# A change to a kernel

A Trainium2 kernel in raw Bass. Each change is traced through the code before it is run; then its result is given, and at the end why.

## The inputs

From the reference program:

~~~python
kernel_name = 'mk_gps_d1_gnn_r8_ba4b7d'
~~~

The reference program's inputs, by name, type and shape:

~~~text
x: float32 [3750, 512]
src: int32 [60000]
dst: int32 [60000]
L0_gnn_mask_idx: int32 [375]
L0_gnn_enc_mask_token: float32 [1, 512]
L0_gnn_W1: float32 [512, 512]
L0_gnn_b1: float32 [512]
L0_gnn_g1: float32 [512]
L0_gnn_beta1: float32 [512]
L0_gnn_W2: float32 [512, 128]
L0_gnn_b2: float32 [128]
L0_gnn_W_e2d: float32 [128, 128]
L0_gnn_W3: float32 [128, 512]
L0_gnn_b3: float32 [512]
L0_gnn_g2: float32 [512]
L0_gnn_beta2: float32 [512]
L0_gnn_W4: float32 [512, 512]
L0_gnn_b4: float32 [512]
L0_mix_qkv_w: float32 [1536, 512]
L0_mix_qkv_b: float32 [1536]
L0_mix_out_w: float32 [512, 512]
L0_mix_out_b: float32 [512]
L0_mix_ln_gamma: float32 [512]
L0_mix_ln_beta: float32 [512]
L0_ffn_Ws: float32 [512, 8]
L0_ffn_bs: float32 [8]
L0_ffn_W1: float32 [8, 512, 256]
L0_ffn_b1: float32 [8, 256]
L0_ffn_W2: float32 [8, 256, 512]
L0_ffn_b2: float32 [8, 512]
~~~

## The kernel

This version passes the check below. Parts that the changes do not touch are left out, as marked.

~~~python
import concourse.bass as bass
from concourse import mybir
from contextlib import ExitStack
F32 = mybir.dt.float32
I32 = mybir.dt.int32
BF16 = mybir.dt.bfloat16
F16 = mybir.dt.float16
ALU = mybir.AluOpType
ACT = mybir.ActivationFunctionType
AX = mybir.AxisListType
P = 128
N = 3750
NT = (N + P - 1) // P
NP = NT * P
D = 512
C = D // P
# ... lines 17 to 21 left out
HD = 64
XE = 8
FF = 256
FC = FF // P
EPS = 1e-5
# ... lines 27 to 39 left out
CREDIT = 2
RND = 6
NR = NT // RND
# ... lines 43 to 48 stand in the diff
                  ("b3", C), ("g2", C), ("beta2", C), ("ffn_b1", XE * FC)):
    COLS[_name] = (sum(w for _, w in COLS.values()), _w)
NCOLS = sum(w for _, w in COLS.values())
# ... lines 52 to 55 left out
class Order:
    def __init__(self, eng, sem):
        self.eng, self.sem, self.base, self.k = eng, sem, 0, 0
    def then(self, ins):
        ins.then_inc(self.sem, 1)
        self.k += 1
        self.eng.wait_ge(self.sem, self.base + self.k)
    def enter(self, i, per_turn):
        self.saved = (self.base, self.k, per_turn)
        self.base, self.k = self.base + self.k + i * per_turn, 0
    def leave(self, turns):
        assert self.k == self.saved[2], (self.k, self.saved[2])
        self.base, self.k = self.saved[0], self.saved[1] + turns * self.saved[2]
class Memory:
    def __init__(self, nc, ctx, tag):
        self.nc, self.ctx, self.tag, self.taken = nc, ctx, tag, []
    def sb(self, name, shape, dt=F32):
        return self.ctx.enter_context(self.nc.sbuf_tensor(f"{self.tag}_{name}", shape, dt))
    def bank(self, name, dt=F32, banks=1):
        return self.ctx.enter_context(self.nc.psum_tensor(f"{self.tag}_{name}_ps", [P, 512 * banks], dt))
    def sem(self, name):
        self.taken.append(self.nc.alloc_semaphore(f"{self.tag}_{name}"))
        return self.taken[-1]
    def end_phase(self):
        self.nc.clear_and_free_semaphores(self.taken)
        self.nc.all_engine_barrier()
    def sems(self, name, n):
        return [self.sem(f"{name}{i}") for i in range(n)]
class Kept:
    def __init__(self, m):
        self.ident = m.sb("ident", [P, P])
        self.ident16 = m.sb("ident16", [P, P], F16)
        self.ones_row = m.sb("ones_row", [1, P])
        self.zero16 = m.sb("zero16", [P, P], F16)
        self.zero32 = m.sb("zero32", [P, P])
        self.nhalf = m.sb("nhalf", [P, 1])
        self.cols = m.sb("cols", [P, NCOLS])
        self.rows = m.sb("rows", [1, NROWS])
# ... lines 94 to 100 left out
    def col(self, name, j=0, w=1):
        o = COLS[name][0]
        return self.cols[:, o + j:o + j + w]
    def row(self, name, a=0, b=None):
        o, w = ROWS[name]
        return self.rows[:, o + a:o + (w if b is None else b)]
def power_of_two_scale(v, order, k, bound, tmp_i, tmp_f):
    order.then(v.tensor_scalar(tmp_f[:, 0:1], bound, 1e-30, 1e30, ALU.max, ALU.min))
    order.then(v.tensor_scalar(tmp_i[:, 0:1], tmp_f[:, 0:1].bitcast(I32), 23, None,
                               ALU.arith_shift_right))
    v.tensor_scalar(tmp_i[:, 1:2], tmp_i[:, 0:1], -1.0, 268.0, ALU.mult, ALU.add)
    order.then(v.tensor_scalar(tmp_i[:, 2:3], tmp_i[:, 0:1], 14.0, None, ALU.subtract))
    order.then(v.tensor_scalar(k.h_scale[:, :].bitcast(I32), tmp_i[:, 1:3], 23, None,
# ... lines 114 to 120 stand in the diff
        parts_i = m.sb("parts_i", [P, 4, BC, P], I32)
        parts = m.sb("parts", [P, 4, BC, P])
        span = m.sb("span", [P, 3, BC, P])
# ... lines 124 to 126 left out
        tri = m.sb("tri", [P, P])
# ... lines 128 to 143 left out
        degn = m.sb("degn", [P, NT])
        ones32 = m.sb("ones32", [P, P])
        diag = m.sb("diag", [P, NT, P])
# ... lines 147 to 152 stand in the diff
        edges_in, params_in = m.sem("edges_in"), m.sem("params_in")
        pads_set, fills, consts = m.sem("pads_set"), m.sem("fills"), m.sem("consts")
        v_order, a_order = m.sem("v_order"), m.sem("a_order")
# ... lines 156 to 159 left out
        hot_ready, hot_used = m.sem("hot_ready"), m.sem("hot_used")
        pass_sum, pass_copied = m.sem("pass_sum"), m.sem("pass_copied")
        deg_sum, deg_copied = m.sem("deg_sum"), m.sem("deg_copied")
        strip_out = m.sems("strip_out", 2)
        degn_ready, pow_ready, diag_ready = m.sem("degn_ready"), m.sem("pow_ready"), m.sem("diag_ready")
        dinvb_sum, dinvb_copied = m.sem("dinvb_sum"), m.sem("dinvb_copied")
        with nc.Block() as block:
# ... lines 167 to 179 left out
            def build_pass(pe, s, w):
# ... lines 181 to 191 left out
                with pe.Fori(g0, g1) as g:
                    for j in range(GRP):
                        pe.wait_ge(hot_ready, GRP * g + j + 1)
# ... lines 195 to 202 left out
            def copy_strip(a, s, u, stored):
                a.wait_ge(strip_out[u], stored)
                for w in range(STG):
                    a.wait_ge(pass_sum, s * STG + w + 1)
                    a.activation(strip[u][:, :, w * SUB:(w + 1) * SUB],
                                 acc[w % 2][:, 0:KB].rearrange("p (k d) -> p k d", d=SUB),
                                 ACT.Copy).then_inc(pass_copied, 1)
                a.wait_ge(deg_sum, s + 1)
                a.activation(deg[:, bass.ds(s * SW, SW)], deg_ps[:, 0:SW], ACT.Copy).then_inc(deg_copied, 1)
            @block.sync
            def _(sp):
# ... lines 214 to 220 left out
                    sp.dma_start(raw[r:r + 1, i, BC - 1, 0:ETAIL], a[EROWS * P:E]
                                 .rearrange("(r p) -> r p", r=1)).then_inc(edges_in, 16)
                sp.dma_start(mraw[:, :], mask_idx).then_inc(params_in, 16)
# ... lines 224 to 240 stand in the diff
                g.memset(k.valid[:, :], 1.0).then_inc(fills, 1)
                g.memset(k.ones_row[:, :], 1.0).then_inc(fills, 1)
                g.memset(k.zero16[:, :], 0.0).then_inc(fills, 1)
                g.memset(k.zero32[:, :], 0.0).then_inc(fills, 1)
                g.memset(k.nhalf[:, :], -0.5).then_inc(fills, 1)
                g.memset(ones16[:, :], 1.0).then_inc(fills, 1)
                g.memset(ones32[:, :], 1.0).then_inc(fills, 1)
                g.wait_ge(fills, 10)
                for t in (k.ident, k.ident16):
                    g.affine_select(out=t[:, :], in_=t[:, :], compare_op=ALU.is_equal, fill=0.0, base=0,
                                    pattern=[[-1, P]], channel_multiplier=1).then_inc(consts, 1)
                g.affine_select(out=tri[:, :], in_=tri[:, :], compare_op=ALU.is_gt, fill=0.0, base=0,
                                pattern=[[1, P]], channel_multiplier=-1).then_inc(consts, 1)
                g.affine_select(out=k.valid[:, :], in_=k.valid[:, :], compare_op=ALU.is_gt, fill=0.0,
                                base=N, pattern=[[-P, NT]], channel_multiplier=-1).then_inc(consts, 1)
                for t, pat, base, cm in ((iota16[:, :], [[1, KB]], 0, 0), (pass_base[:, :], [[KB, P]], 0, 0),
                                         (iota_pass[:, :], [[1, P]], 0, 0), (iota_block[:, :], [[P, BC]], 1, 1)):
                    g.iota(t, pat, base=base, channel_multiplier=cm,
                           allow_small_or_imprecise_dtypes=True).then_inc(consts, 1)
                g.wait_ge(degn_ready, 1)
                g.tensor_tensor(k.dinv[:, :], degn[:, :], k.nhalf[:, 0:1].to_broadcast([P, NT]),
                                ALU.pow).then_inc(pow_ready, 1)
            @block.vector
            def _(v):
# ... lines 265 to 275 left out
                v.tensor_tensor(parts[:, 3], parts[:, 3], parts_i[:, 2], ALU.add).then_inc(keys_ready, 1)
# ... lines 277 to 382 left out
            def _(a):
                a.sem_inc(pass_copied, CREDIT)
                with a.Fori(0, NSTRIP - 2, 2) as s:
                    for u in range(2):
                        copy_strip(a, s + u, u, 8 * s)
                copy_strip(a, NSTRIP - 1, 0, 8 * (NSTRIP - 1))
# ... lines 389 to 403 left out
        st = m.sb("st", [P, 2, 6])
        ag = m.sb("ag", [P, 2, 2])
        ve = m.sb("ve", [P, 2])
        rstd = m.sb("rstd", [P, 2])
        turn, q_ps, k_ps, v_ps = m.bank("turn"), m.bank("q"), m.bank("k"), m.bank("v")
        kv_ps, ks_ps = m.bank("kv"), m.bank("ks")
        w_in, v_order, v_steps = m.sem("w_in"), m.sem("v_order"), m.sem("v_steps")
        x_in, x_used = m.sems("x_in", 2), m.sem("x_used")
        var_ready, rstd_ready = m.sem("var_ready"), m.sem("rstd_ready")
        xm_ready, turned, xmT_ready = m.sem("xm_ready"), m.sem("turned"), m.sem("xmT_ready")
        qkv_sum, exp_ready, v_ready = m.sem("qkv_sum"), m.sem("exp_ready"), m.sem("v_ready")
# ... lines 415 to 535 left out
    W = 2 * P
# ... lines 537 to 551 left out
        y_ps = [m.bank(f"y{u}") for u in range(2)]
        w_in, sel_ready, v_order = m.sem("w_in"), m.sem("sel_ready"), m.sem("v_order")
        fills, hsel_ready = m.sem("fills"), m.sem("hsel_ready")
        o_sum, r_sum, rn_ready, rnb_ready, oT_ready = (m.sem(n_) for n_ in ("o_sum", "r_sum", "rn_ready", "rnb_ready", "oT_ready"))
        y_sum, y_read = m.sem("y_sum"), m.sem("y_read")
# ... lines 557 to 638 left out
RING = 6
# ... lines 640 to 660 left out
        last = pe.matmul(acc[j][:, 0:2], k.zero16[:, :], k.zero16[:, 0:2], start=False, stop=True, skip_group_check=True)
# ... lines 662 to 670 left out
        turn, u_ps = m.bank("turn"), m.bank("u")
        w_in, ring_in, ring_used = m.sem("w_in"), m.sems("ring_in", RING), m.sem("ring_used")
        round_sum, pn_ready, turned, pT_ready = m.sem("round_sum"), m.sem("pn_ready"), m.sem("turned"), m.sem("pT_ready")
# ... lines 674 to 676 left out
            def _(sp):
                sp.dma_start(w[:, :, :], w1.rearrange("(c p) n -> p c n", p=P)).then_inc(w_in, 16)
                load_strips(sp, graph_d, ring, ring_in, ring_used, 0)
# ... lines 680 to 696 left out
            def _(a):
                with a.Fori(0, NT // 2) as i:
                    for u in range(2):
                        a.wait_ge(turned, 2 * i + u + 1)
                        a.wait_ge(u_sum, 2 * i)
                        a.activation(pT[u][:, :, :], turn[:, :].rearrange("p (c n) -> p c n", c=C), ACT.Copy).then_inc(pT_ready, 1)
# ... lines 703 to 727 left out
        st = m.sb("st", [P, C, NG, 6])
        ag = m.sb("ag", [P, C, 2])
        ve, rs, sc, sh = (m.sb(n_, [P, C]) for n_ in ("ve", "rs", "sc", "sh"))
        v_order, var_ready, rstd_ready, coef_ready, done = (m.sem(n_) for n_ in ("v_order", "var_ready", "rstd_ready", "coef_ready", "done"))
# ... lines 732 to 751 left out
            def _(g):
                g.wait_ge(var_ready, 1)
                g.tensor_tensor(rs[:, :], ve[:, :], k.nhalf[:, 0:1].to_broadcast([P, C]), ALU.pow).then_inc(rstd_ready, 1)
            @block.scalar
            def _(a):
                a.wait_ge(coef_ready, 1)
                for c in range(2, C):
                    a.activation(uT[:, c, :], uT[:, c, :], ACT.Relu, scale=sc[:, c:c + 1], bias=sh[:, c:c + 1]).then_inc(done, 1)
                a.wait_ge(done, 2)
# ... lines 761 to 768 left out
        w_in, q_sum, q_read, v_order = m.sem("w_in"), m.sem("q_sum"), m.sem("q_read"), m.sem("v_order")
        with nc.Block() as block:
            @block.sync
            def _(sp):
                sp.dma_start(w[:, :, :], weight.rearrange("(c p) n -> p c n", p=P)).then_inc(w_in, 16)
# ... lines 774 to 818 left out
            def _(sp):
                with sp.Fori(0, NT // NRING) as i:
                    for u in range(NRING):
                        sp.wait_ge(ring_used, i * NRING + u + 1)
                        sp.dma_start(ring[u][:, :], graph_d[bass.ds(i * NRING + u, 1), :, :]
                                     .rearrange("k p d -> (k p) d")).then_inc(ring_in[u], 16)
# ... lines 825 to 841 left out
            def _(v):
                v.wait_ge(z_sum, 1)
                for g in range(NG):
                    c = slice(g * GW, (g + 1) * GW)
                    v.tensor_tensor(zT[:, 0, c], acc[g][:, 0:GW], k.dinv_b[:, c], ALU.mult).then_inc(z_ready, 1)
                v.wait_ge(z_ready, NG)
            @block.scalar
            def _(a):
                if bias is not None:
                    for g in range(NG):
                        c = slice(g * GW, (g + 1) * GW)
                        a.wait_ge(z_ready, g + 1)
                        a.activation(zT[:, 0, c], zT[:, 0, c], ACT.Identity, bias=k.col(bias)).then_inc(done, 1)
                    a.wait_ge(done, NG)
        m.end_phase()
def widen(nc, k, rT, w3, uT):
    with ExitStack() as ctx:
# ... lines 859 to 861 left out
        w_in, u_sum, u_read = m.sem("w_in"), m.sem("u_sum"), m.sem("u_read")
        with nc.Block() as block:
            @block.sync
            def _(sp):
                sp.dma_start(w[:, :], w3).then_inc(w_in, 16)
            @block.tensor
            def _(pe):
                pe.wait_ge(w_in, 16)
                for n in range(C * NG):
                    c, g = divmod(n, NG)
                    if n >= 4:
                        pe.wait_ge(u_read, n - 3)
                    pe.matmul(ps[n % 4][:, 0:GW], w[:, c * P:(c + 1) * P], rT[:, 0, g * GW:(g + 1) * GW], start=True, stop=True).then_inc(u_sum, 1)
            @block.scalar
            def _(a):
                for n in range(C * NG):
                    c, g = divmod(n, NG)
                    a.wait_ge(u_sum, n + 1)
                    a.activation(uT[:, c, g * GW:(g + 1) * GW], ps[n % 4][:, 0:GW], ACT.Identity, bias=k.col("b3", c)).then_inc(u_read, 1)
                a.wait_ge(u_read, C * NG)
        m.end_phase()
def last_features(nc, k, hT, w4, G):
    with ExitStack() as ctx:
        m = Memory(nc, ctx, "feat4")
        w = m.sb("w", [P, C, D])
        top = m.sb("top", [P, NT])
# ... lines 888 to 892 left out
        w_in, g_sum, g_read, top_ready, top_turned, tops_ready, top_sum, v_order = (m.sem(n_) for n_ in (
# ... lines 894 to 897 left out
        with nc.Block() as block:
            @block.sync
            def _(sp):
                sp.dma_start(w[:, :, :], w4.rearrange("(c p) n -> p c n", p=P)).then_inc(w_in, 16)
            @block.tensor
            def _(pe):
# ... lines 904 to 911 left out
                pe.transpose(t_ps[0:1, 0:P], topm[:, 0:1], k.ident[:, :]).then_inc(top_turned, 1)
                pe.wait_ge(tops_ready, 1)
                pe.matmul(t_ps[:, 256:257], k.ones_row[:, :], topm[0:1, 1:2], start=True, stop=True).then_inc(top_sum, 1)
            @block.vector
            def _(v):
                o = Order(v, v_order)
                with v.Fori(0, NT // 2) as i:
                    for u in range(2):
# ... lines 920 to 922 left out
                        v.tensor_scalar(g, g_ps[u][:, :], k.dinv[:, bass.ds(t, 1)], None, ALU.mult).then_inc(g_read, 1)
# ... lines 924 to 926 left out
                v.tensor_reduce(topm[:, 0:1], top[:, :], AX.X, ALU.max).then_inc(top_ready, 1)
                v.wait_ge(top_turned, 1)
                v.tensor_reduce(topm[0:1, 1:2], t_ps[0:1, 0:P], AX.X, ALU.max).then_inc(tops_ready, 1)
                v.wait_ge(top_sum, 1)
                power_of_two_scale(v, o, k, t_ps[:, 256:257], tmp_i, tmp_f)
                with v.Fori(0, NT // 2) as i:
                    o.enter(i, 2)
                    for u in range(2):
                        t = 2 * i + u
                        g = Gf[:, bass.ds(t, 1), :, :].rearrange("p t h n -> p (t h n)")
                        o.then(v.tensor_scalar(hf[u][:, :], g, k.h_scale[:, 0:1], None, ALU.mult))
                        v.tensor_copy(G[:, bass.ds(t, 1), 0, :], hf[u][:, :]).then_inc(hf_ready, 1)
                        v.wait_ge(hf_ready, t + 1)
                        v.tensor_tensor(G[:, bass.ds(t, 1), 1, :], hf[u][:, :], G[:, bass.ds(t, 1), 0, :], ALU.subtract).then_inc(lo_ready, 1)
# ... lines 941 to 947 stand in the diff
        mix = [m.sb(f"mix{u}", [P, D]) for u in range(2)]
        acc = [m.bank(f"acc{j}") for j in range(RND)]
        ring_in, ring_used = m.sems("ring_in", RING), m.sem("ring_used")
        mix_in, round_sum, x2_ready = m.sems("mix_in", 2), m.sem("round_sum"), m.sem("x2_ready")
        with nc.Block() as block:
            @block.sync
            def _(sp):
                load_strips(sp, graph_d, ring, ring_in, ring_used, 0)
            @block.scalar
            def _(a):
                with a.Fori(0, NT // 2) as i:
                    for u in range(2):
                        a.wait_ge(x2_ready, 2 * i)
                        a.dma_start(mix[u][:, :], mix_d[bass.ds((2 * i + u) * P, P), :]).then_inc(mix_in[u], 16)
            @block.vector
            def _(v):
                with v.Fori(0, NR) as r:
                    v.wait_ge(round_sum, r + 1)
                    for j in range(RND):
                        n = r * RND + j
# ... lines 968 to 973 stand in the diff
                pe.sem_inc(ring_used, RING)
                with pe.Fori(0, NR) as r:
# ... lines 976 to 1143 stand in the diff
            with ExitStack() as s2:
                kvs = Memory(nc, s2, "s2").sb("kvs", [P, D + C])
                norm_and_qkv(nc, k, a["x"], a["token"], a["wqkvT"], H, uT, kvs, res_d)
# ... lines 1147 to 1149 left out
            with ExitStack() as s2:
                zT = Memory(nc, s2, "s4").sb("zT", [P, 1, NP])
                narrow_features(nc, k, uT, C, a["w2"], HQ, None, "feat2")
                narrow_propagation(nc, k, graph_d, HQ, zT, "b2", "conv2")
                narrow_features(nc, k, zT, 1, a["weT"], HQ, k.kept, "feat3")
                narrow_propagation(nc, k, graph_d, HQ, zT, None, "conv3")
# ... lines 1156 to 1163 stand in the diff
    n = {k.replace("L0_", ""): np.asarray(v) for k, v in a.items()}
    def by_partition(v):
        return v.reshape(-1, P).T
# ... lines 1167 to 1169 left out
    rows = {"qkv_b": n["mix_qkv_b"], "out_b": n["mix_out_b"], "b4": n["gnn_b4"], "ffn_bs": n["ffn_bs"]}
    x = np.zeros((NP, D), f)
    x[:N] = n["x"]
    return {
# ... lines 1174 to 1177 left out
        "rows": np.concatenate([rows[r] for r in ROWS]).reshape(1, -1),
        "wqkvT": np.ascontiguousarray(n["mix_qkv_w"].T), "woT": np.ascontiguousarray(n["mix_out_w"].T),
        "w1": n["gnn_W1"], "w2": n["gnn_W2"], "weT": np.ascontiguousarray(n["gnn_W_e2d"].T),
# ... lines 1181 to 1187 stand in the diff
    from concourse import mybir as _mybir
    from concourse.bass_utils import run_bass_kernel_spmd as _run
    nc = _bacc.Bacc("TRN2", target_bir_lowering=False, num_devices=1)
# ... lines 1191 to 1197 left out
~~~

## The check

Each version is built for the chip and then run in the instruction-level simulator with its race detector on. The run must end, and the outputs must be finite and agree with the reference within bounds. A version can fail by a data race, a semaphore race, a deadlock, NaN or inf, wrong values, a read of memory that it has not written, or a refusal by the build. The simulator fills memory that was never written with NaN and refuses most reads of bytes that still belong to an earlier tile. The race detector takes semaphore waits and drains, with what follows from them, as order. Queue order serves between TensorE's matmuls and transposes, except in the row-tile case below; on another engine it does not order a compute instruction's write after an earlier compute instruction's read, whatever the distance. It also counts as data races, when nothing orders them, two engines on one PSUM bank and 32-partition quadrant, reads included; two matmuls from different row tiles of one tiling mode into one bank and quadrant; and two Pool instructions in which different Q7 cores both read or both write the same 16 partitions, the cores being counted from each operand's start partition. A wait on an engine's compute instruction covers its earlier compute instructions. Most reads of SBUF or PSUM bytes last written under another tensor's name are refused, padding included.

## Change 1, to the kernel above

~~~diff
--- before.py
+++ after.py
@@ -43,6 +43,10 @@
 RW = RND * P
 NG = 8
 GW = NP // NG
+STILES = 38
+assert STILES >= NT + XE - 1 and STILES % 2 == 0
+XB = 3
+YB = 6
 Q3 = 3
 COLS = {}
 for _name, _w in (("mix_gamma", C), ("mix_beta", C), ("b1", C), ("g1", C), ("beta1", C), ("b2", 1),
@@ -114,7 +118,7 @@
                                ALU.arith_shift_left))
     v.tensor_scalar(k.dsc[:, 0, :], k.dinv[:, :], k.h_scale[:, 0:1], None, ALU.mult)
     order.then(v.tensor_scalar(k.dsc[:, 1, :], k.dinv[:, :], k.h_scale[:, 1:2], None, ALU.mult))
-def build_graph(nc, k, src, dst, mask_idx, token, cols, rows, graph_d):
+def build_graph(nc, k, src, dst, mask_idx, token, cols, rows, graph_d, xs_d):
     with ExitStack() as ctx:
         m = Memory(nc, ctx, "build")
         raw = m.sb("raw", [P, 2, BC, P], I32)
@@ -147,6 +151,8 @@
         tok = m.sb("tok", [P, D])
         tmp_i = m.sb("tmp_i", [P, 4], I32)
         tmp_f = m.sb("tmp_f", [P, 4])
+        zeros = m.sb("zeros", [P, D])
+        zeros_set, zeros_out = m.sem("zeros_set"), m.sem("zeros_out")
         acc = [m.bank(f"acc{u}", banks=2) for u in range(2)]
         turn = [m.bank(f"turn{u}") for u in range(3)]
         deg_ps = m.bank("deg_ps")
@@ -224,17 +230,22 @@
                 sp.dma_start(tok[:, :], token).then_inc(params_in, 16)
                 sp.dma_start(k.cols[:, :], cols).then_inc(params_in, 16)
                 sp.dma_start(k.rows[:, :], rows).then_inc(params_in, 16)
+                sp.wait_ge(zeros_set, 1)
+                sp.dma_start(xs_d.rearrange("(t p) n -> p t n", p=P), zeros[:, :].rearrange("p (a n) -> p a n", a=1)
+                             .to_broadcast([P, STILES + 1, D])).then_inc(zeros_out, 16)
                 with sp.Fori(0, NSTRIP - 2, 2) as i:
                     for u in range(2):
                         store_strip(sp, i + u, u)
                 store_strip(sp, NSTRIP - 1, 0)
                 sp.wait_ge(params_in, 64)
+                sp.wait_ge(zeros_out, 16)
                 sp.wait_ge(strip_out[0], 16 * 8)
                 sp.wait_ge(strip_out[1], 16 * 7)
             @block.gpsimd
             def _(g):
                 g.memset(raw[:, 0, :, :], 0).then_inc(pads_set, 1)
                 g.memset(raw[:, 1, :, :], NP + 2 * SUB).then_inc(pads_set, 1)
+                g.memset(zeros[:, :], 0.0).then_inc(zeros_set, 1)
                 g.memset(k.ident[:, :], 1.0).then_inc(fills, 1)
                 g.memset(k.ident16[:, :], 1.0).then_inc(fills, 1)
                 g.memset(tri[:, :], 1.0).then_inc(fills, 1)
@@ -941,7 +952,7 @@
                     o.leave(NT // 2)
                 v.wait_ge(lo_ready, NT)
         m.end_phase()
-def last_convolution(nc, k, graph_d, H, mix_d, x2):
+def last_convolution(nc, k, graph_d, H, mix_d, x2, x2_stats):
     with ExitStack() as ctx:
         m = Memory(nc, ctx, "conv4")
         ring = [m.sb(f"ring{u}", [P, RW], F16) for u in range(RING)]
@@ -968,6 +979,8 @@
                         v.wait_ge(mix_in[j % 2], 16 * (r * (RND // 2) + j // 2 + 1))
                         v.scalar_tensor_tensor(x2[:, bass.ds(n, 1), :], acc[j][:, :], k.dsc[:, 1, bass.ds(n, 1)],
                                                mix[j % 2][:, :], ALU.mult, ALU.add).then_inc(x2_ready, 1)
+                        v.wait_ge(x2_ready, n + 1)
+                        v.bn_stats(x2_stats[:, bass.ds(n, 1), :].rearrange("p a s -> p (a s)"), x2[:, bass.ds(n, 1), :].rearrange("p a n -> p (a n)"))
                 v.wait_ge(x2_ready, NT)
             @block.tensor
             def _(pe):
@@ -976,168 +989,309 @@
                     pe.wait_ge(x2_ready, r * RND)
                     sum_strips(pe, k, r, H, ring, ring_in, ring_used, acc).then_inc(round_sum, 1)
         m.end_phase()
-def experts(nc, k, x2, ws, w1, w2, b2, out):
-    W = 2 * P
+def route(nc, k, r, ws, x2, x2_stats, xs_d):
     with ExitStack() as ctx:
-        m = Memory(nc, ctx, "moe")
-        w1s = m.sb("w1", [P, C, XE * FF])
-        w2s = m.sb("w2", [P, XE * FC, D])
+        m = Memory(nc, ctx, "route")
         wss = m.sb("ws", [P, C, XE])
-        b2s = m.sb("b2", [XE, D])
         rank = m.sb("rank", [P, XE])
-        xt = [m.sb(f"xt{u}", [P, D]) for u in range(2)]
-        xtT = m.sb("xtT", [P, C, W])
-        hT = [m.sb(f"hT{u}", [P, FC, W]) for u in range(2)]
-        y = [m.sb(f"y{u}", [P, D]) for u in range(2)]
-        st, ag, ve, rs = m.sb("st", [P, 6]), m.sb("ag", [P, 2, 2]), m.sb("ve", [P, 2]), m.sb("rs", [P, 2])
-        lg = m.sb("lg", [P, 2, 4, XE])
-        one = m.sb("one", [P, 2, 8])
-        coT = m.sb("coT", [XE, W])
-        turn, misc = m.bank("turn"), m.bank("misc")
-        h_ps, y_ps = [m.bank(f"h{u}") for u in range(2)], [m.bank(f"y{u}") for u in range(4)]
-        w_in, rank_ready, v_order, v_steps = m.sem("w_in"), m.sem("rank_ready"), m.sem("v_order"), m.sem("v_steps")
-        var_ready, rstd_ready, xt_ready, turned, xtT_ready = (m.sem(n_) for n_ in ("var_ready", "rstd_ready", "xt_ready", "turned", "xtT_ready"))
-        logits, nmax_ready, exp_ready, coef_ready, coef_turned, coT_ready = (m.sem(n_) for n_ in (
-            "logits", "nmax_ready", "exp_ready", "coef_ready", "coef_turned", "coT_ready"))
-        h_sum, h_ready, y_sum, y_read, out_done = m.sem("h_sum"), m.sem("h_ready"), m.sem("y_sum"), m.sem("y_read"), m.sems("out_done", 2)
+        tri = m.sb("tri", [P, P])
+        ones = m.sb("ones", [P, P])
+        not_first = m.sb("not_first", [P, XE, NT])
+        iota_tile = m.sb("iota_tile", [1, STILES])
+        xt = [m.sb(f"xt{u}", [P, D]) for u in range(XB)]
+        xtT = [m.sb(f"xtT{u}", [P, C, P]) for u in range(XB)]
+        ag, ve = m.sb("ag", [P, NT, 2]), m.sb("ve", [P, NT])
+        rs = m.sb("rs", [P, NT])
+        top, total, first = (m.sb(n_, [P, NT]) for n_ in ("top", "total", "first"))
+        below, expd, hot_r, hot, spot = (m.sb(n_, [P, NT, XE]) for n_ in ("below", "expd", "hot_r", "hot", "spot"))
+        in_tile, upto = m.sb("in_tile", [P, XE, NT]), m.sb("upto", [P, XE, NT])
+        tiles_i = m.sb("tiles_i", [P, 2, XE], I32)
+        tiles, ends, base = (m.sb(n_, [P, XE]) for n_ in ("tiles", "ends", "base"))
+        spot_f = m.sb("spot_f", [P, NT])
+        past = m.sb("past", [1, STILES, XE])
+        of_tile = m.sb("of_tile", [1, STILES])
+        turn = [m.bank(f"turn{u}") for u in range(XB)]
+        lg_ps, rk_ps, tot_ps = m.bank("lg"), m.bank("rk"), m.bank("tot")
+        w_in, fills, consts, v_order = m.sem("w_in"), m.sem("fills"), m.sem("consts"), m.sem("v_order")
+        var_ready, rstd_ready, xt_ready, turned, xtT_ready, logits = (m.sem(n_) for n_ in (
+            "var_ready", "rstd_ready", "xt_ready", "turned", "xtT_ready", "logits"))
+        below_ready, exp_ready, hot_ready, ranks = (m.sem(n_) for n_ in ("below_ready", "exp_ready", "hot_ready", "ranks"))
+        spots_ready, row_ready, row_out = m.sem("spots_ready"), m.sem("row_ready"), m.sems("row_out", XB)
+        def per_tile(t):
+            return t[:, :].rearrange("p (t a) -> p t a", a=1).to_broadcast([P, NT, XE])
+        def per_expert(t):
+            return t[:, :].rearrange("p (e a) -> p e a", a=1).to_broadcast([P, XE, NT])
         with nc.Block() as block:
             @block.sync
             def _(sp):
                 sp.dma_start(wss[:, :, :], ws.rearrange("(c p) n -> p c n", p=P)).then_inc(w_in, 16)
-                sp.dma_start(b2s[:, :], b2).then_inc(w_in, 16)
-                sp.dma_start(w1s[:, :, :], w1.rearrange("(c p) n -> p c n", p=P)).then_inc(w_in, 16)
-                sp.dma_start(w2s[:, :, :], w2.rearrange("(c p) n -> p c n", p=P)).then_inc(w_in, 16)
-                with sp.Fori(0, NT // 2) as i:
-                    for u in range(2):
-                        sp.wait_ge(y_read, (i + 1) * (2 * XE + 2))
-                        sp.dma_start(out[bass.ds((2 * i + u) * P, P), :], y[u][:, :]).then_inc(out_done[u], 16)
-                for u in range(2):
-                    sp.wait_ge(out_done[u], 16 * (NT // 2))
             @block.gpsimd
             def _(g):
+                g.memset(tri[:, :], 1.0).then_inc(fills, 1)
+                g.memset(not_first[:, :, :], 1.0).then_inc(fills, 1)
+                g.memset(ones[:, :], 1.0).then_inc(consts, 1)
                 g.iota(rank[:, :], [[-1, XE]], base=XE, channel_multiplier=0,
-                       allow_small_or_imprecise_dtypes=True).then_inc(rank_ready, 1)
-                with g.Fori(0, NT // 2) as i:
-                    for u in range(2):
-                        g.wait_ge(var_ready, 2 * i + u + 1)
-                        g.tensor_tensor(rs[:, u:u + 1], ve[:, u:u + 1], k.nhalf[:, :], ALU.pow).then_inc(rstd_ready, 1)
+                       allow_small_or_imprecise_dtypes=True).then_inc(consts, 1)
+                g.iota(iota_tile[:, :], [[1, STILES]], base=0, channel_multiplier=0,
+                       allow_small_or_imprecise_dtypes=True).then_inc(consts, 1)
+                g.wait_ge(fills, 2)
+                g.affine_select(out=tri[:, :], in_=tri[:, :], compare_op=ALU.is_gt, fill=0.0, base=0,
+                                pattern=[[1, P]], channel_multiplier=-1).then_inc(consts, 1)
+                g.memset(not_first[:, :, 0:1], 0.0).then_inc(consts, 1)
+                g.wait_ge(var_ready, 1)
+                g.tensor_tensor(rs[:, :], ve[:, :], k.nhalf[:, 0:1].to_broadcast([P, NT]), ALU.pow).then_inc(rstd_ready, 1)
+                g.wait_ge(spots_ready, 1)
+                for t in range(NT):
+                    g.wait_ge(row_ready, t + 1)
+                    g.indirect_dma_start(out=xs_d, out_offset=bass.IndirectOffsetOnAxis(ap=r.spots[:, t:t + 1], axis=0),
+                                         in_=xt[t % XB][:, :], in_offset=None).then_inc(row_out[t % XB], 16)
+                for u in range(XB):
+                    g.wait_ge(row_out[u], 16 * (NT // XB))
             @block.vector
             def _(v):
                 o = Order(v, v_order)
-                v.wait_ge(rank_ready, 1)
-                with v.Fori(0, NT // 2) as i:
-                    o.enter(i, 2 * 8)
-                    for u in range(2):
-                        t = 2 * i + u
-                        x = x2[:, bass.ds(t, 1), :].rearrange("p t n -> p (t n)")
-                        o.then(v.bn_stats(st[:, :], x))
-                        v.sem_inc(v_steps)
-                        o.then(v.bn_aggr(ag[:, u, :], st[:, :]))
-                        v.tensor_scalar(ve[:, u:u + 1], ag[:, u, 1:2], EPS, None, ALU.add).then_inc(var_ready, 1)
-                        v.wait_ge(rstd_ready, t + 1)
-                        v.wait_ge(turned, 2 * i)
-                        v.tensor_scalar(xt[u][:, :], x, ag[:, u, 0:1], rs[:, u:u + 1], ALU.subtract,
-                                        ALU.mult).then_inc(xt_ready, 1)
-                        v.wait_ge(logits, t + 1)
-                        o.then(v.tensor_reduce(one[:, u, 0:1], misc[:, u * 64:u * 64 + XE], AX.X, ALU.max))
-                        o.then(v.tensor_scalar(one[:, u, 1:2], one[:, u, 0:1], -1.0, None, ALU.mult))
-                        v.scalar_tensor_tensor(lg[:, u, 1, :], misc[:, u * 64:u * 64 + XE], one[:, u, 0:1], rank[:, :],
-                                               ALU.is_ge, ALU.mult).then_inc(nmax_ready, 1)
-                        v.wait_ge(exp_ready, t + 1)
-                        o.then(v.reciprocal(one[:, u, 3:4], one[:, u, 2:3]))
-                        o.then(v.tensor_reduce(one[:, u, 4:5], lg[:, u, 1, :], AX.X, ALU.max))
-                        o.then(v.tensor_scalar(lg[:, u, 2, :], lg[:, u, 1, :], one[:, u, 4:5], None, ALU.is_equal))
-                        o.then(v.tensor_scalar(lg[:, u, 3, :], lg[:, u, 2, :], one[:, u, 3:4], None, ALU.mult))
-                        v.sem_inc(coef_ready, 1)
-                    v.wait_ge(coef_turned, i + 1)
-                    v.tensor_copy(coT[:, :], misc[0:XE, 128:128 + W]).then_inc(coT_ready, 1)
-                    for e in range(XE + 1):
-                        for u in range(2):
-                            n = i * (2 * XE + 2) + 2 * e + u
-                            v.wait_ge(y_sum, n + 1)
-                            if e:
-                                v.wait_ge(y_read, n - 1)
-                                v.scalar_tensor_tensor(y[u][:, :], y_ps[(2 * e + u) % 4][:, :], lg[:, u, 3, e - 1:e], y[u][:, :],
-                                                       ALU.mult, ALU.add).then_inc(y_read, 1)
-                            else:
-                                v.wait_ge(out_done[u], 16 * i)
-                                v.tensor_tensor(y[u][:, :], y_ps[(2 * e + u) % 4][:, :],
-                                                x2[:, bass.ds(2 * i + u, 1), :].rearrange("p t n -> p (t n)"), ALU.add).then_inc(y_read, 1)
-                    o.leave(NT // 2)
+                for t in range(NT):
+                    last = v.bn_aggr(ag[:, t, :], x2_stats[:, t, :])
+                o.then(last)
+                v.tensor_scalar(ve[:, :], ag[:, :, 1], EPS, None, ALU.add).then_inc(var_ready, 1)
+                v.wait_ge(rstd_ready, 1)
+                def normalise(t, u):
+                    return v.tensor_scalar(xt[u][:, :], x2[:, bass.ds(t, 1), :].rearrange("p t n -> p (t n)"),
+                                           ag[:, bass.ds(t, 1), 0], rs[:, bass.ds(t, 1)], ALU.subtract, ALU.mult)
+                v.sem_inc(xt_ready, 1)
+                with v.Fori(0, NT // XB) as i:
+                    for u in range(XB):
+                        v.wait_ge(turned, XB * i + u + 1)
+                        normalise(XB * i + u, u).then_inc(xt_ready, 1)
+                v.wait_ge(logits, NT)
+                v.wait_ge(consts, 5)
+                lg = lg_ps[:, 0:NT * XE].rearrange("p (t e) -> p t e", e=XE)
+                o.then(v.tensor_reduce(top[:, :], lg, AX.X, ALU.max))
+                v.tensor_tensor(below[:, :, :], lg, per_tile(top), ALU.subtract).then_inc(below_ready, 1)
+                v.wait_ge(below_ready, 1)
+                rank_b = rank[:, :].rearrange("p (a e) -> p a e", a=1).to_broadcast([P, NT, XE])
+                o.then(v.scalar_tensor_tensor(hot_r[:, :, :], below[:, :, :], 0.0, rank_b, ALU.is_ge, ALU.mult))
+                o.then(v.tensor_reduce(first[:, :], hot_r[:, :, :], AX.X, ALU.max))
+                v.tensor_tensor(hot[:, :, :], hot_r[:, :, :], per_tile(first), ALU.is_equal).then_inc(hot_ready, 1)
+                v.wait_ge(exp_ready, 1)
+                o.then(v.tensor_reduce(total[:, :], expd[:, :, :], AX.X, ALU.add))
+                v.reciprocal(r.prob[:, :], total[:, :])
+                v.wait_ge(ranks, 1)
+                o.then(v.tensor_copy(in_tile[:, :, :], tot_ps[:, 0:NT * XE].rearrange("p (t e) -> p e t", e=XE)))
+                o.then(v.tensor_tensor_scan(upto[:, :, :].rearrange("p e t -> p (e t)"), not_first[:, :, :].rearrange("p e t -> p (e t)"),
+                                            in_tile[:, :, :].rearrange("p e t -> p (e t)"), 0.0, ALU.mult, ALU.add))
+                o.then(v.tensor_scalar(tiles_i[:, 0, :], upto[:, :, NT - 1], float(P - 1), None, ALU.add))
+                o.then(v.tensor_scalar(tiles_i[:, 1, :], tiles_i[:, 0, :], 7, None, ALU.arith_shift_right))
+                o.then(v.tensor_copy(tiles[:, :], tiles_i[:, 1, :]))
+                o.then(v.tensor_tensor_scan(ends[:, :], ones[:, 0:XE], tiles[:, :], 0.0, ALU.mult, ALU.add))
+                o.then(v.tensor_tensor(base[:, :], ends[:, :], tiles[:, :], ALU.subtract))
+                o.then(v.tensor_scalar(base[:, :], base[:, :], float(P), None, ALU.mult))
+                o.then(v.tensor_tensor(upto[:, :, :], upto[:, :, :], in_tile[:, :, :], ALU.subtract))
+                o.then(v.tensor_tensor(upto[:, :, :], upto[:, :, :], per_expert(base), ALU.add))
+                o.then(v.tensor_tensor(spot[:, :, :], rk_ps[:, 0:NT * XE].rearrange("p (t e) -> p t e", e=XE),
+                                       upto[:, :, :].rearrange("p e t -> p t e"), ALU.add))
+                o.then(v.tensor_tensor(spot[:, :, :], spot[:, :, :], hot[:, :, :], ALU.mult))
+                o.then(v.tensor_reduce(spot_f[:, :], spot[:, :, :], AX.X, ALU.add))
+                v.tensor_copy(r.spots[:, :], spot_f[:, :]).then_inc(spots_ready, 1)
+                o.then(v.tensor_tensor(past[:, :, :], iota_tile[:, :].rearrange("p (t a) -> p t a", a=1).to_broadcast([1, STILES, XE]),
+                                       ends[0:1, :].rearrange("p (a e) -> p a e", a=1).to_broadcast([1, STILES, XE]), ALU.is_ge))
+                o.then(v.tensor_reduce(of_tile[:, :], past[:, :, :], AX.X, ALU.add))
+                o.then(v.tensor_scalar(r.expert[:, :], of_tile[:, :], XE - 1.0, None, ALU.min))
+                for u in range(XB):
+                    normalise(u, u).then_inc(row_ready, 1)
+                with v.Fori(1, NT // XB) as i:
+                    for u in range(XB):
+                        v.wait_ge(row_out[u], 16 * i)
+                        normalise(XB * i + u, u).then_inc(row_ready, 1)
             @block.scalar
             def _(a):
-                with a.Fori(0, NT // 2) as i:
-                    for u in range(2):
-                        t = 2 * i + u
-                        a.wait_ge(turned, t + 1)
-                        if u == 0:
-                            a.wait_ge(h_sum, i * XE)
-                        a.activation(xtT[:, :, u * P:(u + 1) * P], turn[:, :].rearrange("p (c n) -> p c n", c=C), ACT.Copy).then_inc(xtT_ready, 1)
-                        a.wait_ge(nmax_ready, t + 1)
-                        a.activation(lg[:, u, 0, :], misc[:, u * 64:u * 64 + XE], ACT.Exp, bias=one[:, u, 1:2],
-                                     accum_out=one[:, u, 2:3]).then_inc(exp_ready, 1)
-                    for e in range(XE):
-                        n = i * XE + e
-                        a.wait_ge(h_sum, n + 1)
-                        a.wait_ge(y_sum, i * (2 * XE + 2) + 2 * e)
-                        for f in range(FC):
-                            last = a.activation(hT[e % 2][:, f, :], h_ps[e % 2][:, f * W:(f + 1) * W], ACT.Gelu,
-                                                bias=k.col("ffn_b1", e * FC + f))
-                        last.then_inc(h_ready, 1)
+                with a.Fori(0, NT // XB) as i:
+                    for u in range(XB):
+                        a.wait_ge(turned, XB + XB * i + u + 1)
+                        a.activation(xtT[u][:, :, :], turn[u][:, :].rearrange("p (c n) -> p c n", c=C), ACT.Copy).then_inc(xtT_ready, 1)
+                a.wait_ge(below_ready, 1)
+                a.activation(expd[:, :, :], below[:, :, :], ACT.Exp).then_inc(exp_ready, 1)
             @block.tensor
             def _(pe):
-                pe.wait_ge(w_in, 64)
-                with pe.Fori(0, NT // 2) as i:
-                    for u in range(2):
-                        t = 2 * i + u
-                        pe.wait_ge(xt_ready, t + 1)
-                        pe.wait_ge(xtT_ready, t)
+                pe.wait_ge(w_in, 16)
+                pe.sem_inc(turned, XB)
+                with pe.Fori(0, NT // XB) as i:
+                    for u in range(XB):
+                        t = XB * i + u
+                        pe.wait_ge(xt_ready, t + 2)
                         for c in range(C):
-                            last = pe.transpose(turn[:, c * P:(c + 1) * P], xt[u][:, c * P:(c + 1) * P], k.ident[:, :])
+                            last = pe.transpose(turn[u][:, c * P:(c + 1) * P], xt[u][:, c * P:(c + 1) * P], k.ident[:, :])
                         last.then_inc(turned, 1)
                         pe.wait_ge(xtT_ready, t + 1)
+                        out = lg_ps[:, bass.ds(t * XE, XE)]
                         for c in range(C):
-                            pe.matmul(misc[:, u * 64:u * 64 + XE], xtT[:, c, u * P:(u + 1) * P], wss[:, c, :], start=(c == 0), stop=False)
-                        pe.matmul(misc[:, u * 64:u * 64 + XE], k.ones_row[:, :], k.row("ffn_bs"), start=False, stop=True).then_inc(logits, 1)
-                        if u == 0:
-                            pe.wait_ge(coef_ready, t + 1)
-                    pe.wait_ge(coef_ready, 2 * i + 2)
-                    for u in range(2):
-                        last = pe.transpose(misc[0:XE, 128 + u * P:128 + (u + 1) * P], lg[:, u, 3, :], k.ident[:, :])
-                    last.then_inc(coef_turned, 1)
-                    pe.wait_ge(coT_ready, i + 1)
-                    for e in range(XE + 1):
-                        n0 = i * (2 * XE + 2) + 2 * e
-                        if e < XE:
-                            pe.wait_ge(h_ready, i * XE + e - 1 if e else i * XE)
-                            for f in range(FC):
-                                for c in range(C):
-                                    last = pe.matmul(h_ps[e % 2][:, f * W:(f + 1) * W], w1s[:, c, e * FF + f * P:e * FF + (f + 1) * P],
-                                                     xtT[:, c, :], start=(c == 0), stop=(c == C - 1))
-                            last.then_inc(h_sum, 1)
-                        for u in range(2):
-                            b = y_ps[(2 * e + u) % 4]
-                            pe.wait_ge(y_read, n0 + u - 3 if 2 * e + u >= 3 else i * (2 * XE + 2))
-                            if e == 0:
-                                pe.matmul(b[:, :], coT[:, u * P:(u + 1) * P], b2s[:, :], start=True, stop=True).then_inc(y_sum, 1)
-                            else:
-                                if u == 0:
-                                    pe.wait_ge(h_ready, i * XE + e)
-                                for f in range(FC):
-                                    last = pe.matmul(b[:, :], hT[(e - 1) % 2][:, f, u * P:(u + 1) * P], w2s[:, (e - 1) * FC + f, :],
-                                                     start=(f == 0), stop=(f == FC - 1))
-                                last.then_inc(y_sum, 1)
+                            pe.matmul(out, xtT[u][:, c, :], wss[:, c, :], start=(c == 0), stop=False)
+                        pe.matmul(out, k.ones_row[:, :], k.row("ffn_bs"), start=False, stop=True).then_inc(logits, 1)
+                pe.wait_ge(consts, 5)
+                pe.wait_ge(hot_ready, 1)
+                hots = hot[:, :, :].rearrange("p t e -> p (t e)")
+                pe.matmul(rk_ps[:, 0:NT * XE], tri[:, :], hots, start=True, stop=True)
+                pe.matmul(tot_ps[:, 0:NT * XE], ones[:, :], hots, start=True, stop=True).then_inc(ranks, 1)
+        m.end_phase()
+def run_experts(nc, k, r, b2b, w1s, w2s, w_in, xs_d, ys_d):
+    with ExitStack() as ctx:
+        m = Memory(nc, ctx, "ffn")
+        xs = [m.sb(f"xs{u}", [P, D]) for u in range(2)]
+        xT = [m.sb(f"xT{u}", [P, C, P]) for u in range(2)]
+        w1e = [m.sb(f"w1e{u}", [P, C, FF]) for u in range(2)]
+        b1e = [m.sb(f"b1e{u}", [P, FC]) for u in range(2)]
+        hT = [m.sb(f"hT{u}", [P, FC, P]) for u in range(2)]
+        y = [m.sb(f"y{u}", [P, D]) for u in range(2)]
+        turn, h_ps, y_ps = ([m.bank(f"{n_}{u}") for u in range(2)] for n_ in ("turn", "h", "y"))
+        x_in, turned, xT_ready, w1e_ready, h_sum, h_ready, y_sum, y_ready = (m.sem(n_) for n_ in (
+            "x_in", "turned", "xT_ready", "w1e_ready", "h_sum", "h_ready", "y_sum", "y_ready"))
+        y_out = m.sems("y_out", 2)
+        x_ins = m.sems("x_ins", 2)
+        with nc.Block() as block:
+            @block.sync
+            def _(sp):
+                sp.dma_start(xs[0][:, :], xs_d[0:P, :]).then_inc(x_ins[0], 16)
+                with sp.Fori(0, STILES // 2) as i:
+                    for u in range(2):
+                        t = 2 * i + u
+                        sp.wait_ge(turned, t + 1)
+                        sp.dma_start(xs[1 - u][:, :], xs_d[bass.ds((t + 1) * P, P), :]).then_inc(x_ins[1 - u], 16)
+                for u in range(2):
+                    sp.wait_ge(x_ins[u], 16 * (STILES // 2 + 1 - u))
+            @block.gpsimd
+            def _(g):
+                g.wait_ge(w_in, 48)
+                with g.Fori(0, STILES // 2) as i:
+                    for u in range(2):
+                        t = 2 * i + u
+                        e = g.value_load(r.expert[0:1, bass.ds(t, 1)], min_val=0, max_val=XE - 1)
+                        g.wait_ge(h_ready, t + 1)
+                        g.tensor_copy(w1e[u][:, :, :], w1s[:, :, bass.ds(e * FF, FF)])
+                        g.tensor_copy(b1e[u][:, :], k.cols[:, bass.ds(COLS["ffn_b1"][0] + e * FC, FC)]).then_inc(w1e_ready, 1)
+            @block.vector
+            def _(v):
+                v.sem_inc(y_ready, 2)
+                for u in range(2):
+                    v.sem_inc(y_out[u], 16)
+                with v.Fori(0, STILES // 2) as i:
+                    for u in range(2):
+                        t = 2 * i + u
+                        e = v.value_load(r.expert[0:1, bass.ds(t, 1)], min_val=0, max_val=XE - 1)
+                        v.wait_ge(y_sum, t + 3)
+                        v.wait_ge(y_out[u], 16 * i + 16)
+                        v.tensor_tensor(y[u][:, :], y_ps[u][:, :], b2b[:, bass.ds(e * D, D)], ALU.add).then_inc(y_ready, 1)
+            @block.scalar
+            def _(a):
+                def turn_copy(t, u):
+                    a.wait_ge(turned, t + 2)
+                    a.activation(xT[u][:, :, :], turn[u][:, :].rearrange("p (c n) -> p c n", c=C), ACT.Copy).then_inc(xT_ready, 1)
+                a.sem_inc(h_ready, 2)
+                turn_copy(0, 0)
+                with a.Fori(0, STILES // 2) as i:
+                    for u in range(2):
+                        t = 2 * i + u
+                        a.wait_ge(y_sum, t + 1)
+                        a.wait_ge(h_sum, t + 1)
+                        for f in range(FC):
+                            last = a.activation(hT[u][:, f, :], h_ps[u][:, f * P:(f + 1) * P], ACT.Gelu, bias=b1e[u][:, f:f + 1])
+                        last.then_inc(h_ready, 1)
+                        turn_copy(t + 1, 1 - u)
+                        a.wait_ge(y_ready, t + 3)
+                        a.dma_start(ys_d[bass.ds(t * P, P), :], y[u][:, :]).then_inc(y_out[u], 16)
+                for u in range(2):
+                    a.wait_ge(y_out[u], 16 * (STILES // 2 + 1))
+            @block.tensor
+            def _(pe):
+                pe.sem_inc(turned, 1)
+                pe.sem_inc(y_sum, 2)
+                def turn_rows(u):
+                    for c in range(C):
+                        last = pe.transpose(turn[u][:, c * P:(c + 1) * P], xs[u][:, c * P:(c + 1) * P], k.ident[:, :])
+                    last.then_inc(turned, 1)
+                pe.wait_ge(x_ins[0], 16)
+                turn_rows(0)
+                with pe.Fori(0, STILES // 2) as i:
+                    for u in range(2):
+                        t = 2 * i + u
+                        e = pe.value_load(r.expert[0:1, bass.ds(t, 1)], min_val=0, max_val=XE - 1)
+                        pe.wait_ge(xT_ready, t + 1)
+                        pe.wait_ge(w1e_ready, t + 1)
+                        for f in range(FC):
+                            for c in range(C):
+                                last = pe.matmul(h_ps[u][:, f * P:(f + 1) * P], w1e[u][:, c, f * P:(f + 1) * P], xT[u][:, c, :],
+                                                 start=(c == 0), stop=(c == C - 1))
+                        last.then_inc(h_sum, 1)
+                        pe.wait_ge(x_ins[1 - u], 16 * (i + 1 + u))
+                        turn_rows(1 - u)
+                        pe.wait_ge(h_ready, t + 3)
+                        pe.wait_ge(y_ready, t + 1)
+                        for f in range(FC):
+                            last = pe.matmul(y_ps[u][:, :], hT[u][:, f, :], w2s[:, bass.ds(e * FC + f, 1), :], start=(f == 0), stop=(f == FC - 1))
+                        last.then_inc(y_sum, 1)
+        m.end_phase()
+def gather_out(nc, r, x2, ys_d, out):
+    with ExitStack() as ctx:
+        m = Memory(nc, ctx, "gather")
+        row = [m.sb(f"row{u}", [P, D]) for u in range(YB)]
+        row_in, out_ready, out_done = m.sems("row_in", YB), m.sem("out_ready"), m.sem("out_done")
+        with nc.Block() as block:
+            @block.gpsimd
+            def _(g):
+                for t in range(NT):
+                    if t >= YB:
+                        g.wait_ge(out_ready, t - YB + 1)
+                    g.indirect_dma_start(out=row[t % YB][:, :], out_offset=None, in_=ys_d,
+                                         in_offset=bass.IndirectOffsetOnAxis(ap=r.spots[:, t:t + 1], axis=0)).then_inc(row_in[t % YB], 16)
+            @block.vector
+            def _(v):
+                with v.Fori(0, NT // YB) as i:
+                    for u in range(YB):
+                        t = YB * i + u
+                        v.wait_ge(row_in[u], 16 * i + 16)
+                        v.scalar_tensor_tensor(x2[:, bass.ds(t, 1), :], row[u][:, :], r.prob[:, bass.ds(t, 1)],
+                                               x2[:, bass.ds(t, 1), :], ALU.mult, ALU.add).then_inc(out_ready, 1)
+            @block.sync
+            def _(sp):
+                with sp.Fori(0, NT) as t:
+                    sp.wait_ge(out_ready, t + 1)
+                    sp.dma_start(out[bass.ds(t * P, P), :], x2[:, bass.ds(t, 1), :].rearrange("p t n -> p (t n)")).then_inc(out_done, 16)
+                sp.wait_ge(out_done, 16 * NT)
+        m.end_phase()
+class Routing:
+    def __init__(self, m):
+        self.spots = m.sb("spots", [P, NT], I32)
+        self.prob = m.sb("prob", [P, NT])
+        self.expert = m.sb("expert", [1, STILES], I32)
+def experts(nc, k, x2, x2_stats, ws, w1, w2, b2, xs_d, ys_d, out):
+    with ExitStack() as ctx:
+        m = Memory(nc, ctx, "moe")
+        r = Routing(m)
+        with ExitStack() as c2:
+            mw = Memory(nc, c2, "moew")
+            w1s = mw.sb("w1", [P, C, XE * FF])
+            w2s = mw.sb("w2", [P, XE * FC, D])
+            b2b = mw.sb("b2", [P, XE * D])
+            w_in = m.sem("w_in")
+            nc.sync.dma_start(w1s[:, :, :], w1.rearrange("(c p) n -> p c n", p=P)).then_inc(w_in, 16)
+            nc.sync.dma_start(w2s[:, :, :], w2.rearrange("(c p) n -> p c n", p=P)).then_inc(w_in, 16)
+            nc.sync.dma_start(b2b[:, :], b2).then_inc(w_in, 16)
+            route(nc, k, r, ws, x2, x2_stats, xs_d)
+            run_experts(nc, k, r, b2b, w1s, w2s, w_in, xs_d, ys_d)
+        gather_out(nc, r, x2, ys_d, out)
         m.end_phase()
 def gps_layer(nc, a, out):
     graph_d = nc.dram_tensor("graph_d", [NT, P, NP], F16, kind="Internal").ap()
     res_d = nc.dram_tensor("res_d", [NP, D], F32, kind="Internal").ap()
     mix_d = nc.dram_tensor("mix_d", [NP, D], F32, kind="Internal").ap()
+    xs_d = nc.dram_tensor("xs_d", [(STILES + 1) * P, D], F32, kind="Internal").ap()
+    ys_d = nc.dram_tensor("ys_d", [STILES * P, D], F32, kind="Internal").ap()
     with ExitStack() as top:
         k = Kept(Memory(nc, top, "kept"))
-        build_graph(nc, k, a["src"], a["dst"], a["mask_idx"], a["token"], a["cols"], a["rows"], graph_d)
+        build_graph(nc, k, a["src"], a["dst"], a["mask_idx"], a["token"], a["cols"], a["rows"], graph_d, xs_d)
         big = Memory(nc, top, "s0").sb("big", [P, NT * D])
         x2 = big[:, :].rearrange("p (t n) -> p t n", n=D)
         uT = big[:, :].rearrange("p (c n) -> p c n", n=NP)
+        x2_stats = Memory(nc, top, "s0").sb("x2_stats", [P, NT, 6])
         with ExitStack() as s1:
             H = Memory(nc, s1, "s1").sb("H", [P, NT, 2, D], F16)
             HQ = H[:, :, 0, 0:3 * HID].bitcast(BF16).rearrange("p t (h n) -> p t h n", h=3)
@@ -1156,8 +1310,8 @@
                 widen(nc, k, zT, a["w3"], uT)
             batch_norm_relu(nc, k, uT, "g2", "beta2", "bn2")
             last_features(nc, k, uT, a["w4"], H)
-            last_convolution(nc, k, graph_d, H, mix_d, x2)
-        experts(nc, k, x2, a["ffn_ws"], a["ffn_w1"], a["ffn_w2"], a["ffn_b2"], out)
+            last_convolution(nc, k, graph_d, H, mix_d, x2, x2_stats)
+        experts(nc, k, x2, x2_stats, a["ffn_ws"], a["ffn_w1"], a["ffn_w2"], a["ffn_b2"], xs_d, ys_d, out)
 def lay_out(**a):
     import numpy as np
     f = np.float32
@@ -1181,7 +1335,7 @@
         "w3": n["gnn_W3"], "w4": n["gnn_W4"],
         "ffn_ws": n["ffn_Ws"],
         "ffn_w1": np.ascontiguousarray(n["ffn_W1"].transpose(1, 0, 2).reshape(D, XE * FF)),
-        "ffn_w2": n["ffn_W2"].reshape(XE * FF, D), "ffn_b2": n["ffn_b2"],
+        "ffn_w2": n["ffn_W2"].reshape(XE * FF, D), "ffn_b2": np.ascontiguousarray(np.broadcast_to(n["ffn_b2"].reshape(1, -1), (P, XE * D))),
     }
 def kernel(**inputs):
     import concourse.bacc as _bacc
~~~

### Trace

1. The hunks in order.
 - Constants: STILES=38, XB=3, YB=6. NT=(3750+127)//128=30, NP=3840.
 - `build_graph`: new `zeros` tile, semaphores `zeros_set` and `zeros_out`, a zero fill of `xs_d`.
 - `last_convolution`: `bn_stats` into `x2_stats` after each `x2` tile.
 - `experts` is replaced by `route` (6 banks: turn x3, lg, rk, tot), `run_experts` (6 banks: turn, h, y x2) and `gather_out` (none), with `Routing`, resident weights and a shared `w_in`.
 - `gps_layer`: DRAM `xs_d` (39 tiles), `ys_d` (38 tiles), SBUF `x2_stats` [P,30,6].
 - `lay_out`: `ffn_b2` broadcast to [128, 4096].

2. Constants: the assert needs 38 >= 30+7 and even, which holds. 30/3=10, 30/6=5 and 38/2=19 are whole.

3. Zero fill: `xs_d` viewed [128, 39, 512], source `zeros` [128,1,512] broadcast to the same shape. It waits `zeros_set` 1, and the queue waits `zeros_out` 16. The descriptors number about 39*128/16=312 per engine, far under 65,535. The `fills` count of 10 is untouched. Scatters come phases later.

4. `last_convolution`: `v.wait_ge(x2_ready, n + 1)` precedes the `bn_stats` that reads tile n, so the read follows the write. Input is 512 wide, output 6. Does anything order the last `bn_stats` (n=29) before `bn_aggr` in `route`? `v.wait_ge(x2_ready, NT)` does not cover it, since it was issued after that increment. Between them stands `end_phase` with `all_engine_barrier`, an all-engine barrier being made of drains and waits, and a drain counts as order. Closed by the barrier.

5. Space while the experts run: `big` 61440, `x2_stats` 720, w1 32768, w2 32768, b2b 16384, ffn tiles 4096+4096+8192+16+2048+4096=22544. Sum 166624 B, leaving about 46 KB for `Kept` and `Routing`. Part of `Kept` is left out; its printed tiles other than `rows` are small. Route's own tiles are about 24 KB or less. PSUM needs 6 of 8 banks.

6. `route`, statistics: 30 `bn_aggr`, `o.then(last)` covers them; `ve` goes to Pool through `var_ready`, and `rs` returns through `rstd_ready`. Pool's `consts`: ones, two iotas, tri, the `not_first` memset = 5, matching `wait_ge(consts, 5)`. The two rewrites of tri and `not_first` follow `wait_ge(fills, 2)`.

7. `route`, first loop. `turned` starts at 3, `xt_ready` at 1. For t=0 Vector needs 1, writes xt[0], `xt_ready`=2; PE needs t+2=2. For t=3 Vector needs `turned` 4, i.e. transpose 0 finished, before reusing xt[0]. t=29 needs 30, i.e. transpose 26. ACT waits 3+t+1, so transpose t is complete; earlier matmuls reading `xtT[u]` at t-3 are older on PE and covered. PE waits `xtT_ready` t+1 each trip, so `turn[u]` is free.

8. `lg_ps` takes 30 groups at columns 8t, up to 240. Each `start` clears bits of the bank, yet earlier groups are already complete; the Trainium skill's PSUM page says that only bits are cleared and data stays. Vector reads after `logits` 30, with no PE write to that bank afterwards. No bank conflict.

9. Ranking. tri[p,j]=1 where j>p, so `rk` counts earlier rows in the tile. `tot` gives tile totals on all partitions. The scan with `not_first` zero at t=0 restarts per expert. Tiles = (count+127)>>7 in int32, the ends are a running sum, base=(ends-tiles)*128. Exclusive prefix plus base plus rank, masked by `hot`, gives distinct rows. Ties: `rank` is 8..1, so only the first maximum stays. At most 37 tiles are used, so the largest row is under 4736, inside 4992. In-place rewrites of `base`, `upto` and `spot` each follow an `o.then`. `expert` = number of ends <= t, capped at 7.

10. Scatter. Are the first static `normalise(u, u)` writes free of readers? `v.wait_ge(logits, NT)` covers all transposes. Pool waits `row_ready` t+1. For i=1 Vector waits `row_out[u]` 16, for i=9 it waits 144; Pool finally waits 160 = ten scatters each. Each semaphore has one DMA in flight. Three scatters may be in flight together into `xs_d`, but their rows are distinct. Whether the detector takes actual rows is not printed; by the bytes touched there is no overlap.

11. Weights: three loads raise the outer `w_in` to 48, which `route` does not clear. Pool waits 48; PE reads `w2s` after `w1e_ready`; Vector reads `b2b` after `y_sum`, which follows PE's wait. All are ordered transitively.

12. `run_experts`, input side. `turned` begins at 1, tile 0 makes 2. SP at t needs t+1, i.e. tile t-1 transposed, before loading xs[(t+1)%2]. t=0 passes at once. At t=37 it loads tile 38, rows 4864..4991, present and zeroed. Final counts: x_ins[0] 20 loads =320, x_ins[1] 19 =304, equal to the waits. PE waits 16(i+1) on [1] for tile 2i+1 and 16(i+2) on [0] for tile 2i+2, both exact.

13. `run_experts`, compute. t=0: ACT copied tile 0, Pool needs `h_ready` 1 of the initial 2, PE makes h, transposes tile 1, then waits `h_ready` 3. ACT needs `y_sum` 1 (initial 2) and `h_sum` 1, gives 3, then waits `turned` 3, already supplied. PE needs `y_ready` 1 and gives `y_sum` 3; Vector gives `y_ready` 3; ACT stores. No cycle. At t=2: w1e[0] waits `h_ready` 3 (Gelu 0 done), hT[0] waits `y_sum` 3 (y matmul 0 done), y_ps[0] waits `y_ready` 3 (read 0 done), y[0] waits `y_out[0]` 32 (16 initial + store 0). At t=37 the same offsets hold; the last wait is 16*20=320=16+19*16.

14. `y_out` is a DMA semaphore seeded to 16 by `v.sem_inc`. The DMA page of the Trainium skill says a DMA's semaphore must be 0 at first use. Does this race? The first store needs `y_ready` 3, which follows the seed on Vector, so each threshold is met by one set of increments, and the seed is a multiple of 16. Arithmetic is sound; whether the builder objects is not shown. A residual risk.

15. `value_load` reads `r.expert`, written with `o.then` before the phase barrier; tiles past the last go to expert 7 on zeroed rows, so they stay finite and are never gathered.

16. `gather_out`: t=6 waits `out_ready` 1, so row[0] was consumed; t=29 waits 24. Vector waits `row_in[u]` 16i+16, up to 80 = five gathers. The result is x2 + prob*(y+b2), the former formula. Every output tile is stored after `out_ready` t+1, and `out_done` 480 is waited once. All gathered rows were written in `ys_d`: spots are under 4736 of 4864.

17. Weighing: no certain fault was met. The riskiest new access is the unwaited last `bn_stats` write of `x2_stats`, closed by `end_phase`'s barrier; next are the seeded `y_out` and the overlapping scatters, which are consistent by count and by row. The forecast is a pass.

Verdict before the run: it passes the check (chance of passing: 80 in 100).

### Result

The version passed the check.

## Why change 1 passed

A near version failed with a data race:

~~~text
RaceCondition: Single-core race (core 0)
WRITE(ffn_b1e0) without proper synchronization with prior op READ(ffn_b1e0) which is Activation instruction #557, but this WRITE is only synchronized with Activation instructions through #556.
Prior Instruction I-6401 : ACT Activation wait:S[ffn_h_sum]>=R[Activation_tmp_6398] out=[dt.float32@ffn_hT0_set:[[256, 128], [1, 128]]] in=[dt.float32@ffn_h0_ps_set:[[512, 128], [1, 128]], dt.float32@ffn_b1e0_set:[[2, 128], [1, 1]], 1, 0] func=ActivationFunctionType.Gelu 
Current Instruction I-6273 :  PL TensorCopy out=[dt.float32@ffn_b1e0_set:[[2, 128], [1, 2]]] in=[dt.float32@kept_cols_set:R[Pool_tmp_6280][[49, 128], [1, 2]]]  update:S[ffn_w1e_ready]++1
~~~

From that version to this one:

~~~diff
--- before.py
+++ after.py
@@ -1166,5 +1166,5 @@
                         t = 2 * i + u
                         e = g.value_load(r.expert[0:1, bass.ds(t, 1)], min_val=0, max_val=XE - 1)
-                        g.wait_ge(h_sum, t + 1)
+                        g.wait_ge(h_ready, t + 1)
                         g.tensor_copy(w1e[u][:, :, :], w1s[:, :, bass.ds(e * FF, FF)])
                         g.tensor_copy(b1e[u][:, :], k.cols[:, bass.ds(COLS["ffn_b1"][0] + e * FC, FC)]).then_inc(w1e_ready, 1)
@@ -1186,4 +1186,5 @@
                     a.wait_ge(turned, t + 2)
                     a.activation(xT[u][:, :, :], turn[u][:, :].rearrange("p (c n) -> p c n", c=C), ACT.Copy).then_inc(xT_ready, 1)
+                a.sem_inc(h_ready, 2)
                 turn_copy(0, 0)
                 with a.Fori(0, STILES // 2) as i:
@@ -1191,5 +1192,5 @@
                         t = 2 * i + u
                         a.wait_ge(y_sum, t + 1)
-                        a.wait_ge(h_sum, t + 3)
+                        a.wait_ge(h_sum, t + 1)
                         for f in range(FC):
                             last = a.activation(hT[u][:, f, :], h_ps[u][:, f * P:(f + 1) * P], ACT.Gelu, bias=b1e[u][:, f:f + 1])
@@ -1203,5 +1204,4 @@
             def _(pe):
                 pe.sem_inc(turned, 1)
-                pe.sem_inc(h_sum, 2)
                 pe.sem_inc(y_sum, 2)
                 def turn_rows(u):
@@ -1222,7 +1222,7 @@
                                                  start=(c == 0), stop=(c == C - 1))
                         last.then_inc(h_sum, 1)
-                        pe.wait_ge(x_ins[1 - u], 16 * (i + 1))
+                        pe.wait_ge(x_ins[1 - u], 16 * (i + 1 + u))
                         turn_rows(1 - u)
-                        pe.wait_ge(h_ready, t + 1)
+                        pe.wait_ge(h_ready, t + 3)
                         pe.wait_ge(y_ready, t + 1)
                         for f in range(FC):
~~~

The delicate place is Pool's refill of `w1e[u]` and `b1e[u]` in `run_experts`. `w1e[u]` is read by the tensor engine, but `b1e[u]` is read later, by the Gelu through `bias=b1e[u][:, f:f + 1]`. The buffer is therefore free only after the Gelu of tile t-2.

`g.wait_ge(h_ready, t + 1)` states that. With `a.sem_inc(h_ready, 2)`, tile 2 needs 3, which the last Gelu of tile 0 supplies. That Gelu waited `a.wait_ge(h_sum, t + 1)`, so the matmuls that read `w1e[0]` are covered too.

The near version waited `g.wait_ge(h_sum, t + 1)` with `pe.sem_inc(h_sum, 2)`. Value 3 then meant only that tile 0's matmuls had finished. The message names the pair: Pool TensorCopy I-6273 writes `ffn_b1e0` against Gelu I-6401, with order only through Activation #556, not #557. The rule, from the message, is that a write needs a wait covering the other engine's last read.

The near version also waited `16 * (i + 1)` on `x_ins[0]` when u=1. At i=0 tile 0's own load meets it, so tile 2 could be transposed before landing (no run reports this). `16 * (i + 1 + u)` asks for 32.

On a chip. No chip run of this version is shown, and a pass in the simulator leaves that open.

The trace in hindsight. The forecast was right. Step 13 decided it: "w1e[0] waits `h_ready` 3 (Gelu 0 done)" is the right wait and count, though it names only `w1e`, whose readers are matmuls, and not `b1e`, whose reader is the Gelu. Step 12 recounts correctly the 16(i+2) that the near version lacked. Step 17 ranks `bn_stats`, `y_out` and the scatters as the risks and leaves out this refill. The result settles, for the simulator and build only, step 14's doubt on the seeded `y_out`, step 10's on overlapping scatters, and the room in step 5, which rested on left-out parts of `Kept`. Step 4 rested on the barrier's inner drains, which no printed line shows.

To carry over. When one engine refills several buffers behind a single wait, list the last reader of each buffer, and recount the seeded semaphore to see that the wait covers every one of them, directly or through a wait that the covered reader itself made, here a bias operand read by the activation after the matmul.
